# A change to a kernel

A Trainium2 kernel in raw Bass. Each change is traced through the code before it is run; then its result is given, and at the end why.

## The inputs

The reference program's inputs, by name, type and shape:

~~~text
x: float32 [32, 112, 256]
ctx_1024: float32 [32, 375, 256]
g_xattn: float32 [1]
g_ffn: float32 [1]
L0_xattn_Wq: float32 [64, 256]
L0_xattn_bq: float32 [64]
L0_xattn_Wk: float32 [64, 256]
L0_xattn_bk: float32 [64]
L0_xattn_Wv: float32 [256, 256]
L0_xattn_bv: float32 [256]
L0_ffn_Wr: float32 [256, 8]
L0_ffn_norm_w: float32 [8, 256]
L0_ffn_Wg: float32 [8, 256, 512]
L0_ffn_Wu: float32 [8, 256, 512]
L0_ffn_Wd: float32 [8, 512, 256]
L0_ffn_f_norm: float32 [256]
L0_ffn_fWg: float32 [256, 128]
L0_ffn_fWu: float32 [256, 128]
L0_ffn_fWd: float32 [128, 256]
~~~

## The kernel

This version passes the check below. Parts that the changes do not touch are left out, as marked.

~~~python
import numpy as np
import concourse.bass as bass
from concourse import mybir
from contextlib import ExitStack
F32 = mybir.dt.float32
F32R = mybir.dt.float32r
I32 = mybir.dt.int32
U32 = mybir.dt.uint32
ALU = mybir.AluOpType
ACT = mybir.ActivationFunctionType
AX = mybir.AxisListType
B, S, H, C = 32, 112, 256, 375
KC = C // 3
QK = 64
E, F, FB = 8, 512, 128
E2 = E + 2
CAP = 1024
N = B * S
G = 4
UNIT = 256
COLS = E * CAP // 128
FCOLS = 32
TABLE = COLS + FCOLS
UNITS = 48
PAY = 272
W_FB, W_INV, W_NONE = H + E, H + E + 1, H + E + 2
DUMMY = UNIT
LN_EPS, RMS_EPS = 1e-5, 1e-6
class Chain:
    def __init__(self, engine, sem):
        self.engine, self.sem, self.n = engine, sem, 0
    def put(self, ins):
        ins.then_inc(self.sem, 1)
        self.n += 1
    def link(self, ins):
        self.put(ins)
        self.engine.wait_ge(self.sem, self.n)
    def wait(self):
        self.engine.wait_ge(self.sem, self.n)
    def restart(self):
        if self.n:
            self.engine.wait_ge(self.sem, self.n)
            self.engine.sem_clear(self.sem)
            self.n = 0
def settle(engine, sem):
    engine.sem_inc(sem, 1)
class Counts:
    def __init__(self, engine, j):
        self.engine, self.j, self.kept = engine, j, {}
    def __call__(self, a, c):
        if isinstance(self.j, int):
            return a * self.j + c
        if (a, c) not in self.kept:
            self.kept[a, c] = self.engine.snap(self.j * a + c)
        return self.kept[a, c]
    def wait(self, sem, a, c):
        v = self(a, c)
        if not isinstance(v, int) or v > 0:
            self.engine.wait_ge(sem, v)
def build(nc, x, ctx_rows, g2, wqT, bq, wkT, bk, wvT, bv, wr, norms, wg, wu, wd, fwg, fwu, fwd, out):
    stack = ExitStack()
    with stack:
        def sb(name, shape, dt=F32):
            return stack.enter_context(nc.sbuf_tensor(name, shape, dt))
        def sem(name):
            return stack.enter_context(nc.semaphore(name))
        payload = nc.dram_tensor("payload", [N, PAY], F32).ap()
        ident = sb("ident", [128, 128])
        before = sb("before", [S, S])
# ... lines 70 to 153 left out
        cum_i = sb("cum_i", [128, E + 2], I32)
        step8 = sb("step8", [128, E])
        begun = sb("begun", [128, UNITS, E + 1])
        ucol3 = sb("ucol3", [128, UNITS, E])
        ucol_f = sb("ucol_f", [128, UNITS])
        ucol = sb("ucol", [128, UNITS], I32)
        uhot = sb("uhot", [128, UNITS, E + 1])
        raw_g = sb("raw_g", [128, 2, F])
        raw_u = sb("raw_u", [128, 2, F])
        raw_d = sb("raw_d", [128, 4, H])
        raw_n = sb("raw_n", [128, 2])
        wg_sb = [sb(f"wg_sb{q}", [128, 2, 2, F], F32R) for q in range(2)]
        wu_sb = [sb(f"wu_sb{q}", [128, 2, 2, F], F32R) for q in range(2)]
        wd_sb = [sb(f"wd_sb{q}", [128, 2, 4, H], F32R) for q in range(2)]
        gidx_now = sb("gidx_now", [128, 2], I32)
        sidx_now = sb("sidx_now", [128, 2], I32)
        sidx_u = sb("sidx_u", [128, UNITS, 2], I32)
# ... lines 171 to 182 left out
        bank = [stack.enter_context(nc.psum_tensor(f"bank{i}", [128, 512], F32)) for i in range(8)]
# ... lines 184 to 188 left out
        r_tab = ps_r[:, 128:128 + TABLE]
        r_tot = ps_s[:, 0:E + 2]
        names = ("const_in wts_in w_aff c_gp c_dve c_tanh dve_own act_own pool_own "
                 "st1 rs1_ok y_ok yT_ps c0_ps c1_ps yT_ok c0_ok c1_ok kp_ps qp_ps kp_ok qp_ok s_ps z_ok "
                 "av_ps av_ok o_ps x1_ok st2 rs3_ok h_ok base_ok zs_ok inv_ok inv_rd hT_ps hT_ok lg_ps lg_ok "
                 "top_ok ex_ok pos_ps pos_rd cnt2_ok pos2_ps pos2_rd wd_ok lc_ok hlo_ok hot_ok carried tab_ps tab_ok ext_out "
                 "tot_ps plan_ok rows_ok fill_out raw_gu raw_dn gu_hi gu_split wd_hi wd_split gT_ps gT_hi gT_ok wi_ok hw_ok yo_ok yo_free "
                 "dn_ps settled").split()
        s = {n: sem(n) for n in names}
        x_in = [sem(f"x_in{i}") for i in range(4)]
        ctx_in = [sem(f"ctx_in{i}") for i in range(4)]
        h_out = [sem(f"h_out{i}") for i in range(2)]
        base_out = [sem(f"base_out{i}") for i in range(2)]
        hg_in = [sem(f"hg_in{i}") for i in range(2)]
        added = [sem(f"added{i}") for i in range(2)]
        gate_ps = [sem(f"gate_ps{i}") for i in range(4)]
        up_ps = [sem(f"up_ps{i}") for i in range(4)]
        gel_ok = [sem(f"gel_ok{i}") for i in range(4)]
        prod_ok = [sem(f"prod_ok{i}") for i in range(4)]
        hi_ok = [sem(f"hi_ok{i}") for i in range(4)]
        act_ok = [sem(f"act_ok{i}") for i in range(4)]
        LAST = B // G - 1
        N_CONST = 8
        def groups(engine, body, between=None, before_tail=None, first=0, loop=(2, 7), last=LAST + 3):
            for j in range(first, loop[0]):
                body(j)
            if between:
                between()
            with engine.Fori(loop[0], loop[1]) as j:
                body(j)
            if before_tail:
                before_tail()
            for j in range(loop[1], last):
                body(j)
        def there(j, k, off):
            return not isinstance(j, int) or 0 <= G * j + k + off < B
        def group_there(j, off):
            return not isinstance(j, int) or 0 <= j + off <= LAST
        block = stack.enter_context(nc.Block())
        @block.sync
        def _(sp):
            with nc.allow_non_contiguous_dma(reason="small constants"):
                sp.dma_start(gates[:], g2.rearrange("(o a) -> o a", o=1).to_broadcast([128, 2])).then_inc(s["const_in"], 16)
                sp.dma_start(bq_sb[:], bq.rearrange("(p o) -> p o", o=1)).then_inc(s["const_in"], 16)
                sp.dma_start(bk_sb[:], bk.rearrange("(p o) -> p o", o=1)).then_inc(s["const_in"], 16)
                sp.dma_start(bv_sb[:], bv.rearrange("(o a) -> o a", o=1).to_broadcast([KC, H])).then_inc(s["const_in"], 16)
            sp.dma_start(wv_sb[:], wvT.rearrange("(k p) d -> p k d", p=128)).then_inc(s["const_in"], 16)
            def load_x(row, slot):
                sp.dma_start(x_sb[:, slot, :], x[bass.ds(row, S), :]).then_inc(x_in[slot], 16)
            def load_ctx(ctx_row, slot):
                sp.dma_start(ctx_sb[0:S, slot],
                             ctx_rows[bass.ds(ctx_row, 3 * S), :].rearrange("(p c) d -> p c d", c=3)).then_inc(ctx_in[slot], 16)
                sp.dma_start(ctx_sb[S:KC, slot],
                             ctx_rows[bass.ds(ctx_row + 3 * S, C - 3 * S), :].rearrange("(p c) d -> p c d", c=3)).then_inc(ctx_in[slot], 16)
            load_x(0, 0)
            load_ctx(0, 0)
            sp.dma_start(wq_sb[:], wqT.rearrange("(k p) d -> p k d", p=128)).then_inc(s["const_in"], 16)
            sp.dma_start(wk_sb[:], wkT.rearrange("(k p) d -> p k d", p=128)).then_inc(s["const_in"], 16)
            sp.dma_start(wr_sb[:], wr.rearrange("(k p) d -> p k d", p=128)).then_inc(s["const_in"], 16)
            load_x(S, 1)
            load_ctx(C, 1)
            load_x(2 * S, 2)
            load_ctx(2 * C, 2)
            sp.wait_ge(s["c_gp"], 1)
            sp.dma_start(out[N:N + DUMMY, :].rearrange("(p c) d -> p (c d)", c=2), zeros[:]).then_inc(s["fill_out"], 16)
            def load_gate_up(src_g, src_u, src_n, width):
                sp.dma_start(raw_g[:, :, 0:width], src_g).then_inc(s["raw_gu"], 16)
                sp.dma_start(raw_u[:, :, 0:width], src_u).then_inc(s["raw_gu"], 16)
                with nc.allow_non_contiguous_dma(reason="8 B of a norm's weights per row"):
                    sp.dma_start(raw_n[:], src_n).then_inc(s["raw_gu"], 16)
            def expert_gate_up(e):
                load_gate_up(wg[bass.ds(e, 1)].rearrange("o (k p) f -> p (o k) f", p=128),
                             wu[bass.ds(e, 1)].rearrange("o (k p) f -> p (o k) f", p=128),
                             norms[:, bass.ds(e, 1), :].rearrange("p o k -> p (o k)"), F)
            def expert_down(e):
                sp.dma_start(raw_d[:], wd[bass.ds(e, 1)].rearrange("o (k p) d -> p (o k) d", p=128)).then_inc(s["raw_dn"], 16)
            def steps(j):
                n = Counts(sp, j)
                for k in range(4):
                    if there(j, k, 3):
                        n.wait(s["av_ps"], 4, k)
                        load_ctx(G * C * j + (k + 3) * C, (k + 3) % 4)
                        n.wait(s["x1_ok"], 4, k)
                        load_x(G * S * j + (k + 3) * S, (k + 3) % 4)
                    if there(j, k, -1):
                        row = G * S * j + (k - 1) * S
                        p = (k - 1) % 2
                        n.wait(s["h_ok"], 4, k)
                        sp.dma_start(payload[bass.ds(row, S), 0:H], h_sb[:, p, :]).then_inc(h_out[p], 16)
                        n.wait(s["base_ok"], 4, k)
                        sp.dma_start(out[bass.ds(row, S), :], base[:, p, :]).then_inc(base_out[p], 16)
                    if k == 0 and group_there(j, -2):
                        n.wait(s["wd_ok"], 1, -1)
                        with nc.allow_non_contiguous_dma(reason="64 B of weights per token"):
                            sp.dma_start(payload[bass.ds(G * S * (j - 2), G * S), H:PAY].rearrange("(g p) c -> p g c", g=G),
                                         extra[:]).then_inc(s["ext_out"], 16)
            def weights(e):
                if not isinstance(e, int) or e > 0:
                    sp.wait_ge(s["gu_split"], e)
                expert_gate_up(e)
                if not isinstance(e, int) or e > 0:
                    sp.wait_ge(s["wd_split"], e)
                expert_down(e)
            steps(0)
            weights(0)
            groups(sp, steps, before_tail=lambda: weights(1), first=1)
            with sp.Fori(2, E) as e:
                weights(e)
            sp.wait_ge(s["gu_split"], E)
            load_gate_up(fwg.rearrange("(k p) f -> p k f", p=128), fwu.rearrange("(k p) f -> p k f", p=128), norms[:, E, :], FB)
            sp.wait_ge(s["wd_split"], E)
            sp.dma_start(raw_d[:, 0, :], fwd).then_inc(s["raw_dn"], 16)
            for p in range(2):
                sp.wait_ge(base_out[p], 16 * B // 2)
        @block.gpsimd
        def _(pool):
            own = Chain(pool, s["pool_own"])
            gp = nc.gpsimd
# ... lines 307 to 323 left out
            pool.sem_inc(s["yo_free"], 1)
            pool.sem_inc(s["dn_ps"], 1)
            pool.wait_ge(s["c_tanh"], 3)
            def steps(j):
                n = Counts(pool, j)
                for k in range(4):
                    if there(j, k, 2):
                        p = k % 2
                        n.wait(s["st1"], 4, k + 3)
                        settle(pool, s["settled"])
                        own.link(gp.tensor_scalar(arg1[:, p, :], mv1[:, p, 1:2], 1.0, LN_EPS, ALU.mult, ALU.add))
                        gp.tensor_tensor(rs1[:, p, :], arg1[:, p, :], exph[:], ALU.pow).then_inc(s["rs1_ok"], 1)
                    if there(j, k, 0):
                        n.wait(s["z_ok"], 4, k + 1)
                        n.wait(s["o_ps"], 4, k)
                        own.link(gp.tensor_tensor(zs[:], z_sb[:, k % 2, 0, :], z_sb[:, k % 2, 1, :], ALU.add))
                        gp.tensor_tensor(zs[:], zs[:], z_sb[:, k % 2, 2, :], ALU.add).then_inc(s["zs_ok"], 1)
                    if there(j, k, -1):
                        p = (k - 1) % 2
                        n.wait(s["st2"], 4, k)
                        settle(pool, s["settled"])
                        own.link(gp.tensor_scalar(arg3[:, p, 0:1], mv2[:, p, 1:2], 1.0 + RMS_EPS, RMS_EPS * LN_EPS, ALU.mult, ALU.add))
                        gp.tensor_tensor(rs3[:, p, 0:1], arg3[:, p, 0:1], exph[:], ALU.pow).then_inc(s["rs3_ok"], 1)
                        own.link(gp.tensor_scalar(arg3[:, p, 1:2], mv2[:, p, 1:2], 1.0, LN_EPS, ALU.mult, ALU.add))
                        own.link(gp.tensor_tensor(rs3[:, p, 1:2], arg3[:, p, 1:2], exph[:], ALU.pow))
                        n.wait(s["rs3_ok"], 4, k)
                        own.put(gp.tensor_tensor(rs3[:, p, 2:3], arg3[:, p, 0:1], rs3[:, p, 0:1], ALU.mult))
                        own.put(gp.tensor_tensor(ab[:, p, 2:3], mv2[:, p, 0:1], rs3[:, p, 1:2], ALU.mult))
                        own.link(gp.tensor_scalar(ab[:, p, 0:1], rs3[:, p, 1:2], tg[0:S, 1:2], 1.0, ALU.mult, ALU.add))
                        own.link(gp.tensor_scalar(ab[:, p, 1:2], ab[:, p, 2:3], tg[0:S, 1:2], -1.0, ALU.mult, ALU.mult))
                        n.wait(s["inv_rd"], 4, k - 2)
                        gp.tensor_tensor(inv_t[:, p, :], rs3[:, p, 1:2], rs3[:, p, 2:3], ALU.mult).then_inc(s["inv_ok"], 1)
                        n.wait(base_out[p], 32, 16 * ((k - 1) // 2))
                        settle(pool, s["settled"])
                        gp.tensor_scalar(base[:, p, :], x1[:, p, :], ab[:, p, 0:1], ab[:, p, 1:2], ALU.mult, ALU.add).then_inc(s["base_ok"], 1)
                own.restart()
# ... lines 360 to 364 left out
            groups(pool, steps)
            pool.wait_ge(s["plan_ok"], 1)
            pool.wait_ge(s["ext_out"], 16 * (B // G))
            pool.wait_ge(s["fill_out"], 16)
            for p in range(2):
                pool.wait_ge(h_out[p], 16 * B // 2)
# ... lines 371 to 387 left out
            def scatter(u):
                pool.wait_ge(s["yo_ok"], pool.snap(u + 2))
                own.link(gp.tensor_copy(sidx_now[:], sidx_u[:, bass.ds(u, 1), :].rearrange("p o c -> p (o c)")))
                for i in range(2):
                    gp.indirect_dma_start(out=out, out_offset=bass.IndirectOffsetOnAxis(ap=sidx_now[:, i:i + 1], axis=0),
                                          in_=yo[:, i, :], in_offset=None, compute_op=ALU.add).then_inc(added[i], 16)
# ... lines 394 to 406 left out
                pool.sem_inc(s["yo_free"], 1)
                own.restart()
            scatter(n_units - 1)
            for i in range(2):
                pool.wait_ge(added[i], pool.snap(n_units * 16))
                pool.wait_ge(hg_in[i], pool.snap(n_units * 16 + 32))
        @block.scalar
        def _(act_e):
            sc = nc.scalar
            act_e.wait_ge(s["const_in"], 16 * N_CONST)
            sc.activation(tg[:], gates[:], ACT.Tanh).then_inc(s["c_tanh"], 1)
            act_e.wait_ge(s["c_tanh"], 1)
            sc.activation(wv_sb[:], wv_sb[:], ACT.Copy, scale=tg[:, 0:1]).then_inc(s["c_tanh"], 1)
            sc.activation(bv_sb[:], bv_sb[:], ACT.Copy, scale=tg[0:KC, 0:1]).then_inc(s["c_tanh"], 1)
            def head(n, k, off):
                c = k + off + 1
                n.wait(s["c0_ps"], 4, c)
                sc.activation(ctxT[:, 0, :], ps_c0[:, 0:C], ACT.Copy).then_inc(s["c0_ok"], 1)
                n.wait(s["c1_ps"], 4, c)
                sc.activation(ctxT[:, 1, :], ps_c1[:, 0:C], ACT.Copy).then_inc(s["c1_ok"], 1)
                n.wait(s["yT_ps"], 4, c)
                sc.activation(yT[:], ps_q[:, 0:2 * S].rearrange("p (k q) -> p k q", k=2), ACT.Copy).then_inc(s["yT_ok"], 1)
            def proj(n, k, off):
                c = k + off + 1
                n.wait(s["kp_ps"], 4, c)
                sc.activation(kpT[:], ps_k[0:QK, 0:C], ACT.Identity, bias=bk_sb[:]).then_inc(s["kp_ok"], 1)
                n.wait(s["qp_ps"], 4, c)
                sc.activation(qpT[:], ps_q[0:QK, 2 * S:3 * S], ACT.Identity, bias=bq_sb[:]).then_inc(s["qp_ok"], 1)
            def hot_rows(n, part):
                size = 3
# ... lines 437 to 442 left out
                sc.activation(hot_lo[:, part * size:(part + 1) * size, :], off[:, part * size:(part + 1) * size, :],
                              ACT.Relu, scale=-1.0, bias=ones[0:S, 0:1]).then_inc(s["hlo_ok"], 1)
            def steps(j):
                n = Counts(act_e, j)
                for k in range(4):
                    if there(j, k, 0):
                        n.wait(s["s_ps"], 4, k + 1)
                        n.wait(s["zs_ok"], 4, k - 1)
                        sc.activation(z_sb[:, k % 2], ps_s[0:KC, 0:3 * S].rearrange("p (c q) -> p c q", c=3),
                                      ACT.Sigmoid, scale=1.0 / float(np.sqrt(QK))).then_inc(s["z_ok"], 1)
                    if there(j, k, -2):
                        n.wait(s["hT_ps"], 4, k - 1)
                        sc.activation(hT[:], ps_v[:, 2 * S:4 * S].rearrange("p (k q) -> p k q", k=2), ACT.Copy).then_inc(s["hT_ok"], 1)
                    if k == 2 and group_there(j, -1):
                        n.wait(s["top_ok"], 1, 0)
                        sc.activation(sg[:, 0, :], expo[:], ACT.Sigmoid)
                        sc.activation(sg[:, 1, :], expo[:], ACT.Sigmoid, scale=-1.0).then_inc(s["ex_ok"], 1)
                    if k < 2 and group_there(j, -2):
                        hot_rows(n, 3 * k)
                    if there(j, k, 0):
                        n.wait(s["av_ps"], 4, k + 1)
                        sc.activation(avT[:], ps_v[:, 0:2 * S].rearrange("p (k q) -> p k q", k=2), ACT.Copy).then_inc(s["av_ok"], 1)
                    if k == 0 and group_there(j, -2):
                        hot_rows(n, 1)
                    if there(j, k, 1):
                        proj(n, k, 1)
                    if k == 0 and group_there(j, -2):
                        hot_rows(n, 2)
                    if there(j, k, 2):
                        head(n, k, 2)
            n = Counts(act_e, 0)
            head(n, -2, 2)
            proj(n, -1, 1)
            head(n, -1, 2)
            def split_gate_up(q, count):
                act_e.wait_ge(s["raw_gu"], count(48))
                for k in range(2):
                    sc.activation(wg_sb[q][:, 0, k, :], raw_g[:, k, :], ACT.Copy, scale=raw_n[:, k:k + 1])
                    last = sc.activation(wu_sb[q][:, 0, k, :], raw_u[:, k, :], ACT.Copy, scale=raw_n[:, k:k + 1])
                last.then_inc(s["gu_hi"], 1)
            def split_down(q, count):
                act_e.wait_ge(s["raw_dn"], count(16))
                sc.activation(wd_sb[q][:, 0], raw_d[:], ACT.Copy).then_inc(s["wd_hi"], 1)
            def split_first():
                split_gate_up(0, lambda m: m)
                split_down(0, lambda m: m)
            groups(act_e, steps, between=split_first)
            act_e.wait_ge(s["plan_ok"], 1)
            def next_hT(u1):
                act_e.wait_ge(s["gT_ps"], u1)
                sc.activation(hgT[:, 0, :], bank[0][:], ACT.Copy).then_inc(s["gT_hi"], 1)
            def unit(g, ft):
                g1 = act_e.snap(g + 1)
                def upper(f):
                    act_e.wait_ge(prod_ok[f], g1)
                    sc.activation(act[:, 0, f, :], prod[:, f, :], ACT.Copy).then_inc(hi_ok[f], 1)
                for f in range(ft):
                    act_e.wait_ge(gate_ps[f], g1)
                    sc.activation(gel[:, f, :], bank[1 + f % 2][:, 0:UNIT], ACT.Gelu).then_inc(gel_ok[f], 1)
                    if f > 0:
                        upper(f - 1)
                upper(ft - 1)
                next_hT(act_e.snap(g + 2))
            next_hT(1)
            with act_e.Fori(0, E // 2) as i2:
                for q in range(2):
                    lo = act_e.value_load(cum_i[0:1, bass.ds(i2 * 2 + q, 1)], min_val=0, max_val=UNITS - 3)
                    hi = act_e.value_load(cum_i[0:1, bass.ds(i2 * 2 + (q + 1), 1)], min_val=1, max_val=UNITS - 3)
                    count = lambda m: act_e.snap(i2 * (2 * m) + (q + 2) * m)
                    act_e.wait_ge(s["dn_ps"], act_e.snap(lo + 1))
                    split_gate_up(1 - q, count)
                    with act_e.Fori(lo, hi) as g:
                        unit(g, 4)
                    split_down(1 - q, count)
            lo = act_e.value_load(cum_i[0:1, E:E + 1], min_val=E, max_val=UNITS - 3)
            hi = act_e.value_load(cum_i[0:1, E + 1:E + 2], min_val=E + 1, max_val=UNITS - 3)
            with act_e.Fori(lo, hi) as g:
                unit(g, 1)
        @block.vector
        def _(dve):
            own = Chain(dve, s["dve_own"])
            v = nc.vector
            dve.sem_inc(s["yo_ok"], 1)
# ... lines 526 to 536 left out
            def stats1(n, k, off):
                slot, p = (k + off) % 4, (k + off) % 2
                n.wait(x_in[slot], 16, 16 * ((k + off) // 4 + 1))
                own.link(v.bn_stats(stat1[:, p, :], x_sb[:, slot, :]))
                v.bn_aggr(mv1[:, p, :], stat1[:, p, :]).then_inc(s["st1"], 1)
            def normal1(n, k, off):
                slot, p = (k + off) % 4, (k + off) % 2
                n.wait(s["rs1_ok"], 4, k + off + 1)
                n.wait(s["yT_ps"], 4, k + off - 1)
                v.tensor_scalar(y_sb[:, p, :], x_sb[:, slot, :], mv1[:, p, 0:1], rs1[:, p, :],
                                ALU.subtract, ALU.mult).then_inc(s["y_ok"], 1)
            def top2():
                rev = rev8[:].unsqueeze(1).to_broadcast([S, G, E])
# ... lines 550 to 566 left out
            def carry_on(total, counts, n_e, ok_sem, n):
                own.link(v.tensor_reduce(out=csum[:, 0:n_e], in_=counts[:].bitcast(F32).rearrange("p g e -> p e g"), axis=AX.X, op=ALU.add))
                own.link(v.tensor_tensor(total[:, 0:n_e], total[:, 0:n_e].bitcast(F32), csum[:, 0:n_e], ALU.add))
            def one_pos(n, src, psem, rsem, dst):
                n.wait(s[psem], 1, 0)
                v.tensor_tensor(pm[:], oh[:], src.unsqueeze(2).to_broadcast([S, G, 2, E]), ALU.mult).then_inc(s[rsem], 1)
                n.wait(s[rsem], 1, 0)
                own.link(v.tensor_reduce(out=dst, in_=pm[:], axis=AX.X, op=ALU.add))
# ... lines 575 to 591 left out
            def weights(n):
                n.wait(s["ex_ok"], 1, 0)
                own.link(v.reciprocal(ex[:], sg[:, 1, :]))
                own.link(v.tensor_tensor(ex[:], ex[:], sg[:, 0, :], ALU.mult))
                exv = ex[:].rearrange("p (g e) -> p g e", e=E)
                own.put(v.tensor_tensor(wnum[:], exv, cnt2[:, :, 0:E].bitcast(F32), ALU.mult))
                own.link(v.tensor_reduce(out=den[:, 0, :], in_=exv, axis=AX.X, op=ALU.add))
                own.link(v.reciprocal(den[:, 1, :], den[:, 0, :]))
                own.link(v.tensor_scalar(den[:, 0, :], den[:, 1, :], tg[0:S, 1:2], None, ALU.mult))
                v.tensor_tensor(extra[:, :, 0:E], wnum[:], den[:, 0, :].unsqueeze(2).to_broadcast([S, G, E]),
                                ALU.mult).then_inc(s["wd_ok"], 1)
# ... lines 603 to 610 left out
            def add_table(n):
                n.wait(s["tab_ps"], 1, -1)
                v.tensor_tensor(table[:], table[:], r_tab, ALU.add).then_inc(s["tab_ok"], 1)
            def next_ids(n):
                own.link(v.tensor_scalar(ids[:], ids[:], float(G * S), None, ALU.add))
            def steps(j):
                n = Counts(dve, j)
                tail = isinstance(j, int) and j > LAST
                for k in range(4):
# ... lines 620 to 644 left out
                    if there(j, k, -1):
                        n.wait(s["rs3_ok"], 4, k)
                        n.wait(h_out[p], 32, 16 * ((k - 1) // 2))
                        v.tensor_scalar(h_sb[:, p, :], x1[:, p, :], mv2[:, p, 0:1], rs3[:, p, 0:1],
                                        ALU.subtract, ALU.mult).then_inc(s["h_ok"], 1)
                    if k == 2 and group_there(j, -1):
                        carry_on(carry, cnt, E, None, n)
# ... lines 652 to 680 left out
            n = Counts(dve, 0)
            stats1(n, -2, 2)
            stats1(n, -1, 2)
            normal1(n, -2, 2)
            normal1(n, -1, 2)
            own.restart()
            def split_gate_up(q, count):
                dve.wait_ge(s["gu_hi"], count)
                for k in range(2):
                    own.put(v.scalar_tensor_tensor(wg_sb[q][:, 1, k, :], raw_g[:, k, :], raw_n[:, k:k + 1],
                                                   wg_sb[q][:, 0, k, :].bitcast(F32), ALU.mult, ALU.subtract))
                    last = v.scalar_tensor_tensor(wu_sb[q][:, 1, k, :], raw_u[:, k, :], raw_n[:, k:k + 1],
                                                  wu_sb[q][:, 0, k, :].bitcast(F32), ALU.mult, ALU.subtract)
                    if k == 0:
                        own.put(last)
                own.wait()
                last.then_inc(s["gu_split"], 1)
            def split_down(q, count):
                dve.wait_ge(s["wd_hi"], count)
                v.tensor_tensor(wd_sb[q][:, 1], raw_d[:], wd_sb[q][:, 0].bitcast(F32), ALU.subtract).then_inc(s["wd_split"], 1)
            def split_first():
                split_gate_up(0, 1)
                split_down(0, 1)
                own.restart()
            groups(dve, steps, between=split_first, last=LAST + 2)
            dve.wait_ge(s["tot_ps"], 1)
            own.link(v.tensor_scalar(tot_i[:], r_tot[:, 0:E + 1], float(UNIT - 1), None, ALU.add))
            own.link(v.tensor_single_scalar(tot_i[:], tot_i[:], 8, ALU.logical_shift_right))
            own.link(v.tensor_scalar(nun[:], tot_i[:], 1.0, None, ALU.max))
            own.put(v.memset(cum[:], 0.0))
            own.wait()
# ... lines 712 to 720 left out
            dve.sem_inc(s["plan_ok"], 1)
# ... lines 722 to 731 left out
            dve.sem_inc(s["rows_ok"], 1)
            def weights_of(u, u16):
                for i in range(2):
                    dve.wait_ge(hg_in[i], u16)
                own.link(v.tensor_tensor(w9[:], hg[:, :, H:W_FB + 1], uhot[:, bass.ds(u, 1), :].to_broadcast([128, 2, E + 1]), ALU.mult))
                own.put(v.tensor_reduce(out=w_next[:], in_=w9[:], axis=AX.X, op=ALU.add))
                own.link(v.tensor_reduce(out=w_exp[:], in_=w9[:, :, 0:E], axis=AX.X, op=ALU.add))
                v.tensor_tensor(wi_next[:], w_exp[:], hg[:, :, W_INV], ALU.mult).then_inc(s["wi_ok"], 1)
            def next_hT(u1):
                dve.wait_ge(s["gT_hi"], u1)
                v.tensor_tensor(hgT[:, 1, :], bank[0][:], hgT[:, 0, :].bitcast(F32), ALU.subtract).then_inc(s["gT_ok"], 1)
            def unit(g, ft):
                g1 = dve.snap(g + 1)
                g2 = dve.snap(g + 2)
                def product(f):
                    dve.wait_ge(gel_ok[f], g1)
                    dve.wait_ge(up_ps[f], g1)
                    v.tensor_tensor(prod[:, f, :], gel[:, f, :], bank[3 + f % 2][:, 0:UNIT], ALU.mult).then_inc(prod_ok[f], 1)
                def lower(f):
                    dve.wait_ge(hi_ok[f], g1)
                    v.tensor_tensor(act[:, 1, f, :], prod[:, f, :], act[:, 0, f, :].bitcast(F32), ALU.subtract).then_inc(act_ok[f], 1)
                for f in range(ft):
                    product(f)
                    if f > 0:
                        lower(f - 1)
                    if f == min(2, ft - 1):
                        weights_of(g + 1, dve.snap(g * 16 + 32))
                lower(ft - 1)
                next_hT(g2)
                dve.wait_ge(s["yo_free"], g1)
                dve.wait_ge(s["hw_ok"], g1)
                dve.wait_ge(s["dn_ps"], g2)
                par = dve.snap(g & 1)
                for i in range(2):
                    ins = v.scalar_tensor_tensor(yo[:, i, :], bank[5 + i][:, 0:H], w_now[:, i:i + 1],
                                                 hw[:, bass.ds(par * 2 + i, 1), :].rearrange("p o d -> p (o d)"), ALU.mult, ALU.add)
                    if i == 0:
                        own.put(ins)
                        own.wait()
                ins.then_inc(s["yo_ok"], 1)
                dve.wait_ge(s["yo_ok"], g2)
                own.put(v.tensor_copy(w_now[:], w_next[:]))
                own.restart()
            weights_of(0, 16)
            own.link(v.tensor_copy(w_now[:], w_next[:]))
            own.restart()
            next_hT(1)
            with dve.Fori(0, E // 2) as i2:
                for q in range(2):
                    lo = dve.value_load(cum_i[0:1, bass.ds(i2 * 2 + q, 1)], min_val=0, max_val=UNITS - 3)
                    hi = dve.value_load(cum_i[0:1, bass.ds(i2 * 2 + (q + 1), 1)], min_val=1, max_val=UNITS - 3)
                    count = dve.snap(i2 * 2 + (q + 2))
                    split_gate_up(1 - q, count)
                    own.restart()
                    with dve.Fori(lo, hi) as g:
                        unit(g, 4)
                    split_down(1 - q, count)
            lo = dve.value_load(cum_i[0:1, E:E + 1], min_val=E, max_val=UNITS - 3)
            hi = dve.value_load(cum_i[0:1, E + 1:E + 2], min_val=E + 1, max_val=UNITS - 3)
            with dve.Fori(lo, hi) as g:
                unit(g, 1)
        @block.tensor
        def _(pe):
            t = nc.tensor
            def mm(o, l, r, first, last):
                return t.matmul(o, l, r, start=first, stop=last)
            def transposes(n, k, off):
# ... lines 799 to 828 left out
            def table_part(n):
# ... lines 830 to 833 left out
                last.then_inc(s["tab_ps"], 1)
            def steps(j):
                n = Counts(pe, j)
                tail = isinstance(j, int) and j == LAST + 1
                for k in range(4):
# ... lines 839 to 869 left out
                    if k > 0 and group_there(j, -2 if k == 1 else -1):
                        n.wait(s["lg_ok"], 4, min(k - 2, B - 4 * j) if isinstance(j, int) else k - 2)
                    if k == 1 and group_there(j, -2) and not tail:
                        table_part(n)
                    if k == 2 and group_there(j, -1):
                        ranks(n, r_pos, cnt, carry, E, "top_ok", "pos_ps")
                    if k == 3 and group_there(j, -1):
                        ranks(n, r_pos2, cnt2, carry2, E2, "cnt2_ok", "pos2_ps")
                        if tail:
                            pe.wait_ge(s["carried"], 1)
                            mm(r_tot[:, 0:E + 1], ones[0:S, :], carry2[:, 0:E + 1].bitcast(F32), True, True).then_inc(s["tot_ps"], 1)
                    if there(j, k, 1):
                        projections(n, k, 1)
# ... lines 883 to 894 left out
                    if tail and k == 1:
                        pe.wait_ge(s["lg_ok"], B)
                        table_part(n)
                        pe.wait_ge(s["tab_ok"], LAST)
                    if there(j, k, 2):
                        transposes(n, k, 2)
            pe.wait_ge(s["c_dve"], 1)
            pe.wait_ge(s["c_tanh"], 3)
            n = Counts(pe, 0)
            transposes(n, -2, 2)
            projections(n, -1, 1)
            transposes(n, -1, 2)
            groups(pe, steps)
            pe.wait_ge(s["plan_ok"], 1)
            def next_hT(u16):
                for i in range(2):
                    pe.wait_ge(hg_in[i], u16)
                    for h in range(2):
                        last = t.transpose(bank[0][:, h * UNIT + i * 128:h * UNIT + (i + 1) * 128],
                                           hg[:, i, h * 128:(h + 1) * 128], ident[:])
                last.then_inc(s["gT_ps"], 1)
            def unit(g, e1, ft, q):
                g1 = pe.snap(g + 1)
                parts = ((0, 0), (0, 1), (1, 0))
                pe.wait_ge(s["gT_ok"], g1)
                for f in range(ft):
                    for w, bk_, done, read in ((wg_sb[q], bank[1 + f % 2], gate_ps[f], gel_ok), (wu_sb[q], bank[3 + f % 2], up_ps[f], prod_ok)):
                        if f >= 2:
                            pe.wait_ge(read[f - 2], g1)
                        for h in range(2):
                            for a, b in parts:
                                last = mm(bk_[:, 0:UNIT], w[:, a, h, f * 128:(f + 1) * 128], hgT[:, b, h * UNIT:(h + 1) * UNIT],
                                          h == 0 and (a, b) == (0, 0), h == 1 and (a, b) == (1, 0))
                        last.then_inc(done, 1)
                pe.wait_ge(s["yo_ok"], g1)
                pe.wait_ge(s["wd_split"], e1)
                for f in range(ft):
                    pe.wait_ge(act_ok[f], g1)
                    for i in range(2):
                        for a, b in parts:
                            last = mm(bank[5 + i][:, 0:H], act[:, a, f, i * 128:(i + 1) * 128], wd_sb[q][:, b, f, :],
                                      f == 0 and (a, b) == (0, 0), f == ft - 1 and (a, b) == (1, 0))
                    if f == ft - 1:
                        last.then_inc(s["dn_ps"], 1)
                    if f == 0:
                        next_hT(pe.snap(g * 16 + 32))
            next_hT(16)
            with pe.Fori(0, E // 2) as i2:
                for q in range(2):
                    lo = pe.value_load(cum_i[0:1, bass.ds(i2 * 2 + q, 1)], min_val=0, max_val=UNITS - 3)
                    hi = pe.value_load(cum_i[0:1, bass.ds(i2 * 2 + (q + 1), 1)], min_val=1, max_val=UNITS - 3)
                    e1 = pe.snap(i2 * 2 + (q + 1))
                    pe.wait_ge(s["gu_split"], e1)
                    settle(pe, s["settled"])
                    with pe.Fori(lo, hi) as g:
                        unit(g, e1, 4, q)
            lo = pe.value_load(cum_i[0:1, E:E + 1], min_val=E, max_val=UNITS - 3)
            hi = pe.value_load(cum_i[0:1, E + 1:E + 2], min_val=E + 1, max_val=UNITS - 3)
            pe.wait_ge(s["gu_split"], E + 1)
            settle(pe, s["settled"])
            with pe.Fori(lo, hi) as g:
                unit(g, E + 1, 1, 0)
def kernel(**inputs):
    import numpy as _np
    import concourse.bacc as _bacc
    from concourse.bass_utils import run_bass_kernel_spmd as _run
    a = {k: _np.asarray(v) for k, v in inputs.items()}
    norms = _np.concatenate([a["L0_ffn_norm_w"], a["L0_ffn_f_norm"][None]], 0)
    arrays = {
        "x": a["x"].reshape(N, H),
        "ctx_rows": a["ctx_1024"].reshape(B * C, H),
        "g2": _np.concatenate([a["g_xattn"], a["g_ffn"]]),
        "wqT": a["L0_xattn_Wq"].T, "bq": a["L0_xattn_bq"],
        "wkT": a["L0_xattn_Wk"].T, "bk": a["L0_xattn_bk"],
        "wvT": a["L0_xattn_Wv"].T, "bv": a["L0_xattn_bv"],
        "wr": a["L0_ffn_Wr"],
        "norms": norms.reshape(E + 1, 2, 128).transpose(2, 0, 1),
        "wg": a["L0_ffn_Wg"], "wu": a["L0_ffn_Wu"], "wd": a["L0_ffn_Wd"],
        "fwg": a["L0_ffn_fWg"], "fwu": a["L0_ffn_fWu"], "fwd": a["L0_ffn_fWd"],
    }
    arrays = {k: _np.ascontiguousarray(v) for k, v in arrays.items()}
    nc = _bacc.Bacc("TRN2", target_bir_lowering=False, num_devices=1)
    args = [nc.dram_tensor(k, v.shape, mybir.dt.from_np(v.dtype), kind="ExternalInput").ap() for k, v in arrays.items()]
    out = nc.dram_tensor("out", [N + DUMMY, H], F32, kind="ExternalOutput").ap()
    build(nc, *args, out)
    r = _run(nc, [arrays], core_ids=[0])
    return r.results[0]["out"][:N].reshape(B, S, H)
~~~

## The check

Each version is built for the chip and then run in the instruction-level simulator with its race detector on. The run must end, and the outputs must be finite and agree with the reference within bounds. A version can fail by a data race, a semaphore race, a deadlock, NaN or inf, wrong values, a read of memory that it has not written, or a refusal by the build. The simulator fills memory that was never written with NaN and refuses most reads of bytes that still belong to an earlier tile.

## Change 1, to the kernel above

~~~diff
--- before.py
+++ after.py
@@ -158,10 +158,10 @@
         ucol_f = sb("ucol_f", [128, UNITS])
         ucol = sb("ucol", [128, UNITS], I32)
         uhot = sb("uhot", [128, UNITS, E + 1])
-        raw_g = sb("raw_g", [128, 2, F])
-        raw_u = sb("raw_u", [128, 2, F])
-        raw_d = sb("raw_d", [128, 4, H])
-        raw_n = sb("raw_n", [128, 2])
+        raw_g = [sb(f"raw_g{q}", [128, 2, F]) for q in range(2)]
+        raw_u = [sb(f"raw_u{q}", [128, 2, F]) for q in range(2)]
+        raw_d = [sb(f"raw_d{q}", [128, 4, H]) for q in range(2)]
+        raw_n = [sb(f"raw_n{q}", [128, 2]) for q in range(2)]
         wg_sb = [sb(f"wg_sb{q}", [128, 2, 2, F], F32R) for q in range(2)]
         wu_sb = [sb(f"wu_sb{q}", [128, 2, 2, F], F32R) for q in range(2)]
         wd_sb = [sb(f"wd_sb{q}", [128, 2, 4, H], F32R) for q in range(2)]
@@ -192,7 +192,7 @@
                  "st1 rs1_ok y_ok yT_ps c0_ps c1_ps yT_ok c0_ok c1_ok kp_ps qp_ps kp_ok qp_ok s_ps z_ok "
                  "av_ps av_ok o_ps x1_ok st2 rs3_ok h_ok base_ok zs_ok inv_ok inv_rd hT_ps hT_ok lg_ps lg_ok "
                  "top_ok ex_ok pos_ps pos_rd cnt2_ok pos2_ps pos2_rd wd_ok lc_ok hlo_ok hot_ok carried tab_ps tab_ok ext_out "
-                 "tot_ps plan_ok rows_ok fill_out raw_gu raw_dn gu_hi gu_split wd_hi wd_split gT_ps gT_hi gT_ok wi_ok hw_ok yo_ok yo_free "
+                 "tot_ps plan_ok rows_ok fill_out first_hi piece_hi rest_hi split_ok act_split gT_ps gT_hi gT_ok wi_ok hw_ok yo_ok yo_free "
                  "dn_ps settled").split()
         s = {n: sem(n) for n in names}
         x_in = [sem(f"x_in{i}") for i in range(4)]
@@ -204,6 +204,7 @@
         gate_ps = [sem(f"gate_ps{i}") for i in range(4)]
         up_ps = [sem(f"up_ps{i}") for i in range(4)]
         gel_ok = [sem(f"gel_ok{i}") for i in range(4)]
+        raw_in = [sem(f"raw_in{q}") for q in range(2)]
         prod_ok = [sem(f"prod_ok{i}") for i in range(4)]
         hi_ok = [sem(f"hi_ok{i}") for i in range(4)]
         act_ok = [sem(f"act_ok{i}") for i in range(4)]
@@ -224,6 +225,9 @@
             return not isinstance(j, int) or 0 <= G * j + k + off < B
         def group_there(j, off):
             return not isinstance(j, int) or 0 <= j + off <= LAST
+        def first_quarter(engine, lo, hi):
+            n = engine.snap((hi - lo) & 7)
+            return engine.snap((n - (n >> 2)) & 3)
         block = stack.enter_context(nc.Block())
         @block.sync
         def _(sp):
@@ -251,17 +255,17 @@
             load_ctx(2 * C, 2)
             sp.wait_ge(s["c_gp"], 1)
             sp.dma_start(out[N:N + DUMMY, :].rearrange("(p c) d -> p (c d)", c=2), zeros[:]).then_inc(s["fill_out"], 16)
-            def load_gate_up(src_g, src_u, src_n, width):
-                sp.dma_start(raw_g[:, :, 0:width], src_g).then_inc(s["raw_gu"], 16)
-                sp.dma_start(raw_u[:, :, 0:width], src_u).then_inc(s["raw_gu"], 16)
+            def load(q, src_g, src_u, src_n, src_d, width, rows):
+                sp.dma_start(raw_g[q][:, :, 0:width], src_g).then_inc(raw_in[q], 16)
+                sp.dma_start(raw_u[q][:, :, 0:width], src_u).then_inc(raw_in[q], 16)
+                sp.dma_start(raw_d[q][:, 0:rows, :], src_d).then_inc(raw_in[q], 16)
                 with nc.allow_non_contiguous_dma(reason="8 B of a norm's weights per row"):
-                    sp.dma_start(raw_n[:], src_n).then_inc(s["raw_gu"], 16)
-            def expert_gate_up(e):
-                load_gate_up(wg[bass.ds(e, 1)].rearrange("o (k p) f -> p (o k) f", p=128),
-                             wu[bass.ds(e, 1)].rearrange("o (k p) f -> p (o k) f", p=128),
-                             norms[:, bass.ds(e, 1), :].rearrange("p o k -> p (o k)"), F)
-            def expert_down(e):
-                sp.dma_start(raw_d[:], wd[bass.ds(e, 1)].rearrange("o (k p) d -> p (o k) d", p=128)).then_inc(s["raw_dn"], 16)
+                    sp.dma_start(raw_n[q][:], src_n).then_inc(raw_in[q], 16)
+            def load_expert(e, q):
+                load(q, wg[bass.ds(e, 1)].rearrange("o (k p) f -> p (o k) f", p=128),
+                     wu[bass.ds(e, 1)].rearrange("o (k p) f -> p (o k) f", p=128),
+                     norms[:, bass.ds(e, 1), :].rearrange("p o k -> p (o k)"),
+                     wd[bass.ds(e, 1)].rearrange("o (k p) d -> p (o k) d", p=128), F, 4)
             def steps(j):
                 n = Counts(sp, j)
                 for k in range(4):
@@ -282,22 +286,18 @@
                         with nc.allow_non_contiguous_dma(reason="64 B of weights per token"):
                             sp.dma_start(payload[bass.ds(G * S * (j - 2), G * S), H:PAY].rearrange("(g p) c -> p g c", g=G),
                                          extra[:]).then_inc(s["ext_out"], 16)
-            def weights(e):
-                if not isinstance(e, int) or e > 0:
-                    sp.wait_ge(s["gu_split"], e)
-                expert_gate_up(e)
-                if not isinstance(e, int) or e > 0:
-                    sp.wait_ge(s["wd_split"], e)
-                expert_down(e)
             steps(0)
-            weights(0)
-            groups(sp, steps, before_tail=lambda: weights(1), first=1)
-            with sp.Fori(2, E) as e:
-                weights(e)
-            sp.wait_ge(s["gu_split"], E)
-            load_gate_up(fwg.rearrange("(k p) f -> p k f", p=128), fwu.rearrange("(k p) f -> p k f", p=128), norms[:, E, :], FB)
-            sp.wait_ge(s["wd_split"], E)
-            sp.dma_start(raw_d[:, 0, :], fwd).then_inc(s["raw_dn"], 16)
+            load_expert(0, 0)
+            steps(1)
+            load_expert(1, 1)
+            groups(sp, steps, first=2)
+            with sp.Fori(1, E // 2) as i:
+                for q in range(2):
+                    sp.wait_ge(s["split_ok"], sp.snap(2 * i + (q - 1)))
+                    load_expert(sp.snap(2 * i + q), q)
+            sp.wait_ge(s["split_ok"], E - 1)
+            load(0, fwg.rearrange("(k p) f -> p k f", p=128), fwu.rearrange("(k p) f -> p k f", p=128), norms[:, E, :],
+                 fwd.rearrange("(k p) d -> p k d", p=128), FB, 1)
             for p in range(2):
                 sp.wait_ge(base_out[p], 16 * B // 2)
         @block.gpsimd
@@ -474,24 +474,21 @@
             head(n, -2, 2)
             proj(n, -1, 1)
             head(n, -1, 2)
-            def split_gate_up(q, count):
-                act_e.wait_ge(s["raw_gu"], count(48))
+            def upper_parts(q, cols, f):
                 for k in range(2):
-                    sc.activation(wg_sb[q][:, 0, k, :], raw_g[:, k, :], ACT.Copy, scale=raw_n[:, k:k + 1])
-                    last = sc.activation(wu_sb[q][:, 0, k, :], raw_u[:, k, :], ACT.Copy, scale=raw_n[:, k:k + 1])
-                last.then_inc(s["gu_hi"], 1)
-            def split_down(q, count):
-                act_e.wait_ge(s["raw_dn"], count(16))
-                sc.activation(wd_sb[q][:, 0], raw_d[:], ACT.Copy).then_inc(s["wd_hi"], 1)
+                    sc.activation(wg_sb[q][:, 0, k, cols], raw_g[q][:, k, cols], ACT.Copy, scale=raw_n[q][:, k:k + 1])
+                    sc.activation(wu_sb[q][:, 0, k, cols], raw_u[q][:, k, cols], ACT.Copy, scale=raw_n[q][:, k:k + 1])
+                return sc.activation(wd_sb[q][:, 0, f, :], raw_d[q][:, f, :], ACT.Copy)
             def split_first():
-                split_gate_up(0, lambda m: m)
-                split_down(0, lambda m: m)
+                act_e.wait_ge(raw_in[0], 64)
+                upper_parts(0, slice(0, F), slice(0, 4)).then_inc(s["first_hi"], 1)
             groups(act_e, steps, between=split_first)
             act_e.wait_ge(s["plan_ok"], 1)
             def next_hT(u1):
                 act_e.wait_ge(s["gT_ps"], u1)
                 sc.activation(hgT[:, 0, :], bank[0][:], ACT.Copy).then_inc(s["gT_hi"], 1)
-            def unit(g, ft):
+            own = Chain(act_e, s["act_split"])
+            def unit(g, ft, lo=None, q=None):
                 g1 = act_e.snap(g + 1)
                 def upper(f):
                     act_e.wait_ge(prod_ok[f], g1)
@@ -499,6 +496,9 @@
                 for f in range(ft):
                     act_e.wait_ge(gate_ps[f], g1)
                     sc.activation(gel[:, f, :], bank[1 + f % 2][:, 0:UNIT], ACT.Gelu).then_inc(gel_ok[f], 1)
+                    if f == 0 and ft > 1:
+                        r = act_e.snap((g - lo) & 3)
+                        upper_parts(1 - q, bass.ds(r * 128, 128), bass.ds(r, 1)).then_inc(s["piece_hi"], 1)
                     if f > 0:
                         upper(f - 1)
                 upper(ft - 1)
@@ -506,14 +506,18 @@
             next_hT(1)
             with act_e.Fori(0, E // 2) as i2:
                 for q in range(2):
-                    lo = act_e.value_load(cum_i[0:1, bass.ds(i2 * 2 + q, 1)], min_val=0, max_val=UNITS - 3)
+                    if q == 0:
+                        lo = act_e.value_load(cum_i[0:1, bass.ds(i2 * 2, 1)], min_val=0, max_val=UNITS - 3)
                     hi = act_e.value_load(cum_i[0:1, bass.ds(i2 * 2 + (q + 1), 1)], min_val=1, max_val=UNITS - 3)
-                    count = lambda m: act_e.snap(i2 * (2 * m) + (q + 2) * m)
+                    act_e.wait_ge(raw_in[1 - q], act_e.snap(i2 * 64 + (q + 1) * 64))
                     act_e.wait_ge(s["dn_ps"], act_e.snap(lo + 1))
-                    split_gate_up(1 - q, count)
                     with act_e.Fori(lo, hi) as g:
-                        unit(g, 4)
-                    split_down(1 - q, count)
+                        unit(g, 4, lo, q)
+                    with act_e.Fori(first_quarter(act_e, lo, hi), 4) as r:
+                        own.put(upper_parts(1 - q, bass.ds(r * 128, 128), bass.ds(r, 1)))
+                        own.restart()
+                    act_e.sem_inc(s["rest_hi"], 1)
+                    lo = hi
             lo = act_e.value_load(cum_i[0:1, E:E + 1], min_val=E, max_val=UNITS - 3)
             hi = act_e.value_load(cum_i[0:1, E + 1:E + 2], min_val=E + 1, max_val=UNITS - 3)
             with act_e.Fori(lo, hi) as g:
@@ -684,24 +688,19 @@
             normal1(n, -2, 2)
             normal1(n, -1, 2)
             own.restart()
-            def split_gate_up(q, count):
-                dve.wait_ge(s["gu_hi"], count)
+            def lower_gate_up(q, cols):
                 for k in range(2):
-                    own.put(v.scalar_tensor_tensor(wg_sb[q][:, 1, k, :], raw_g[:, k, :], raw_n[:, k:k + 1],
-                                                   wg_sb[q][:, 0, k, :].bitcast(F32), ALU.mult, ALU.subtract))
-                    last = v.scalar_tensor_tensor(wu_sb[q][:, 1, k, :], raw_u[:, k, :], raw_n[:, k:k + 1],
-                                                  wu_sb[q][:, 0, k, :].bitcast(F32), ALU.mult, ALU.subtract)
-                    if k == 0:
-                        own.put(last)
-                own.wait()
-                last.then_inc(s["gu_split"], 1)
-            def split_down(q, count):
-                dve.wait_ge(s["wd_hi"], count)
-                v.tensor_tensor(wd_sb[q][:, 1], raw_d[:], wd_sb[q][:, 0].bitcast(F32), ALU.subtract).then_inc(s["wd_split"], 1)
+                    for w, raw in ((wg_sb[q], raw_g[q]), (wu_sb[q], raw_u[q])):
+                        own.put(v.scalar_tensor_tensor(w[:, 1, k, cols], raw[:, k, cols], raw_n[q][:, k:k + 1],
+                                                       w[:, 0, k, cols].bitcast(F32), ALU.mult, ALU.subtract))
+            def lower_down(q, f):
+                own.put(v.tensor_tensor(wd_sb[q][:, 1, f, :], raw_d[q][:, f, :], wd_sb[q][:, 0, f, :].bitcast(F32), ALU.subtract))
             def split_first():
-                split_gate_up(0, 1)
-                split_down(0, 1)
+                dve.wait_ge(s["first_hi"], 1)
+                lower_gate_up(0, slice(0, F))
+                lower_down(0, slice(0, 4))
                 own.restart()
+                dve.sem_inc(s["split_ok"], 1)
             groups(dve, steps, between=split_first, last=LAST + 2)
             dve.wait_ge(s["tot_ps"], 1)
             own.link(v.tensor_scalar(tot_i[:], r_tot[:, 0:E + 1], float(UNIT - 1), None, ALU.add))
@@ -740,7 +739,7 @@
             def next_hT(u1):
                 dve.wait_ge(s["gT_hi"], u1)
                 v.tensor_tensor(hgT[:, 1, :], bank[0][:], hgT[:, 0, :].bitcast(F32), ALU.subtract).then_inc(s["gT_ok"], 1)
-            def unit(g, ft):
+            def unit(g, ft, lo=None, q=None):
                 g1 = dve.snap(g + 1)
                 g2 = dve.snap(g + 2)
                 def product(f):
@@ -754,10 +753,16 @@
                     product(f)
                     if f > 0:
                         lower(f - 1)
+                    if f == 1:
+                        r = dve.snap((g - lo) & 3)
+                        dve.wait_ge(s["piece_hi"], g1)
+                        lower_gate_up(1 - q, bass.ds(r * 128, 128))
                     if f == min(2, ft - 1):
                         weights_of(g + 1, dve.snap(g * 16 + 32))
                 lower(ft - 1)
                 next_hT(g2)
+                if ft > 1:
+                    lower_down(1 - q, bass.ds(r, 1))
                 dve.wait_ge(s["yo_free"], g1)
                 dve.wait_ge(s["hw_ok"], g1)
                 dve.wait_ge(s["dn_ps"], g2)
@@ -778,14 +783,19 @@
             next_hT(1)
             with dve.Fori(0, E // 2) as i2:
                 for q in range(2):
-                    lo = dve.value_load(cum_i[0:1, bass.ds(i2 * 2 + q, 1)], min_val=0, max_val=UNITS - 3)
+                    if q == 0:
+                        lo = dve.value_load(cum_i[0:1, bass.ds(i2 * 2, 1)], min_val=0, max_val=UNITS - 3)
                     hi = dve.value_load(cum_i[0:1, bass.ds(i2 * 2 + (q + 1), 1)], min_val=1, max_val=UNITS - 3)
-                    count = dve.snap(i2 * 2 + (q + 2))
-                    split_gate_up(1 - q, count)
-                    own.restart()
                     with dve.Fori(lo, hi) as g:
-                        unit(g, 4)
-                    split_down(1 - q, count)
+                        unit(g, 4, lo, q)
+                    dve.wait_ge(s["rest_hi"], dve.snap(i2 * 2 + (q + 1)))
+                    settle(dve, s["settled"])
+                    with dve.Fori(first_quarter(dve, lo, hi), 4) as r:
+                        lower_gate_up(1 - q, bass.ds(r * 128, 128))
+                        lower_down(1 - q, bass.ds(r, 1))
+                        own.restart()
+                    dve.sem_inc(s["split_ok"], 1)
+                    lo = hi
             lo = dve.value_load(cum_i[0:1, E:E + 1], min_val=E, max_val=UNITS - 3)
             hi = dve.value_load(cum_i[0:1, E + 1:E + 2], min_val=E + 1, max_val=UNITS - 3)
             with dve.Fori(lo, hi) as g:
@@ -913,7 +923,7 @@
                         last = t.transpose(bank[0][:, h * UNIT + i * 128:h * UNIT + (i + 1) * 128],
                                            hg[:, i, h * 128:(h + 1) * 128], ident[:])
                 last.then_inc(s["gT_ps"], 1)
-            def unit(g, e1, ft, q):
+            def unit(g, ft, q):
                 g1 = pe.snap(g + 1)
                 parts = ((0, 0), (0, 1), (1, 0))
                 pe.wait_ge(s["gT_ok"], g1)
@@ -927,7 +937,6 @@
                                           h == 0 and (a, b) == (0, 0), h == 1 and (a, b) == (1, 0))
                         last.then_inc(done, 1)
                 pe.wait_ge(s["yo_ok"], g1)
-                pe.wait_ge(s["wd_split"], e1)
                 for f in range(ft):
                     pe.wait_ge(act_ok[f], g1)
                     for i in range(2):
@@ -941,19 +950,20 @@
             next_hT(16)
             with pe.Fori(0, E // 2) as i2:
                 for q in range(2):
-                    lo = pe.value_load(cum_i[0:1, bass.ds(i2 * 2 + q, 1)], min_val=0, max_val=UNITS - 3)
+                    if q == 0:
+                        lo = pe.value_load(cum_i[0:1, bass.ds(i2 * 2, 1)], min_val=0, max_val=UNITS - 3)
                     hi = pe.value_load(cum_i[0:1, bass.ds(i2 * 2 + (q + 1), 1)], min_val=1, max_val=UNITS - 3)
-                    e1 = pe.snap(i2 * 2 + (q + 1))
-                    pe.wait_ge(s["gu_split"], e1)
+                    pe.wait_ge(s["split_ok"], pe.snap(i2 * 2 + (q + 1)))
                     settle(pe, s["settled"])
                     with pe.Fori(lo, hi) as g:
-                        unit(g, e1, 4, q)
+                        unit(g, 4, q)
+                    lo = hi
             lo = pe.value_load(cum_i[0:1, E:E + 1], min_val=E, max_val=UNITS - 3)
             hi = pe.value_load(cum_i[0:1, E + 1:E + 2], min_val=E + 1, max_val=UNITS - 3)
-            pe.wait_ge(s["gu_split"], E + 1)
+            pe.wait_ge(s["split_ok"], E + 1)
             settle(pe, s["settled"])
             with pe.Fori(lo, hi) as g:
-                unit(g, E + 1, 1, 0)
+                unit(g, 1, 0)
 def kernel(**inputs):
     import numpy as _np
     import concourse.bacc as _bacc
~~~

### Trace

1. The diff, in order.
 - `raw_g`, `raw_u`, `raw_d`, `raw_n` become two SBUF slots each. Growth is 4+4+4 KiB and 8 bytes per partition.
 - Semaphores: six names go (`raw_gu raw_dn gu_hi gu_split wd_hi wd_split`). `first_hi piece_hi rest_hi split_ok act_split` and `raw_in[0..1]` come.
 - `first_quarter` computes a start index from `hi - lo`.
 - SP: `load(q, ...)` issues four DMAs on `raw_in[q]`. Experts 0 and 1 load early, experts 2..7 and the fallback behind `split_ok`.
 - ACT: `upper_parts` writes the upper halves of `wg_sb/wu_sb/wd_sb[q]`, one quarter per unit, then a rest loop.
 - DVE: `lower_gate_up` and `lower_down` write the lower halves in each unit, then a rest loop and `split_ok`.
 - PE: the `wd_split` and `gu_split` waits become `split_ok`.
 - All engines: `lo = hi` replaces a second `value_load`.

2. Space and operands. The full SBUF total includes left-out declarations, so it cannot be formed. Semaphores go up by one net. A quarter `bass.ds(r * 128, 128)` with r in 0..3 ends at 512 = F, and `bass.ds(r, 1)` stays within 4 rows. `wd_sb[q][:, 0, ds(r,1), :]` and `raw_d[q][:, ds(r,1), :]` are both [128,1,256]. The fallback `raw_d[0][:, 0:1, :]` matches `fwd` as [128,1,256]. All these operands are in SBUF and legal for ACT and DVE.

3. `first_quarter` by hand: n = (hi-lo)&7, result (n-(n>>2))&3. n=1 gives 1, 2 gives 2, 3 gives 3. n=4 gives (4-1)&3 = 3, 5 gives 0, 6 gives 1, 7 gives 2, and 0 (eight units) gives 0. Is any quarter skipped? Units do quarters 0..min(n,4)-1, and the start is never above n, so coverage is complete. The loop is never empty, and for n=4 quarter 3 is done a second time, with the same values.

4. SP against the consumers. Loads 0 and 1 need no wait, as their slots are fresh. In the loop, i=1, q=0 waits `split_ok` 1, made after `split_first` has used slot 0. i=1, q=1 waits 2, made after the first expert pass has split expert 1 from slot 1. i=3, q=1 waits 6. The fallback waits E-1 = 7, made after expert 6 is split. ACT waits `raw_in[1-q] >= i2*64 + (q+1)*64`. At i2=0, q=0 that is raw_in[1]>=64, the first load. At i2=0, q=1 it is raw_in[0]>=128, loads 0 and 2. At i2=3, q=1 it is raw_in[0]>=320, the loads of experts 0, 2, 4, 6 and the fallback. A slot's next load is issued only after its previous one was consumed, so only one load's four DMAs count toward each multiple of 64. The Trainium skill ("DMA: Bandwidth & Descriptors") warns against sharing a semaphore between in-flight DMAs when an intermediate count is waited for; here the full 64 is waited for. The counts agree.

5. Columns 128.. of the fallback slot and rows 1..3 of `raw_d[0]` hold expert 6's data, which was written. The results there are not read, since PE runs `unit(g, 1, 0)`. This closes.

6. Overwrite of weights in use. ACT writes slot 1-q after `dn_ps >= lo+1`. Pool gives 1 and units 0..lo-1 give lo, so the previous expert's last down matmul in that slot is complete. DVE writes the lower half only after `piece_hi >= g1`, which is later. PE reads the slot after `split_ok >= i2*2+q+1`: split_first gives 1 and each pass adds 1. `dve.sem_inc(s["split_ok"], 1)` follows `own.restart()`, which waits on every `own.put`. This closes.

7. Deadlock in the new in-unit wait. DVE waits `piece_hi >= g1` after product(1). ACT raises it at f=0, after `gate_ps[0]`, and needs no DVE product first. PE's gate for f=2 waits `gel_ok[0]`, which precedes `upper_parts`. There is no cycle. `own` on ACT counts one put per rest iteration, waits 1 and clears; on DVE there are five puts, a wait for 5 and a clear, and `unit` ends with `own.restart()`. The loop-carried counts start at 0.

8. Rewrites within the unit loop. For n<=4 none occur there. For n>=5, ACT in unit g would rewrite the quarter that DVE read in unit g-4. `gate_ps[0] >= g+1` needs PE past unit g-1, whose `yo_ok >= g` implies that DVE unit g-2 has finished. Those lower parts lie before `own.wait()` and the last `yo` write. This is ordered.

9. Rewrites in the rest loop. Question: with n=4 the rest loop starts at quarter 3, the quarter that the last unit (r = 3&3 = 3) just handled. Is DVE finished with it?
 - Gate and up: DVE's `lower_gate_up` in unit hi-1 is issued after product(1) and before product(3). ACT's `upper(3)` waits `prod_ok[3] >= g1`, and the VectorE queue is strict FIFO, so the reads of `wg_sb[1-q][:,0,..]` precede ACT's rest writes.
 - Down: DVE's order at the end of the unit is `lower(ft - 1)`, `next_hT(g2)`, then `lower_down(1 - q, bass.ds(r, 1))`. The last reads `wd_sb[1-q][:, 0, 3, :]`. Here `next_hT(g2)` waits `gT_hi >= g2`, which ACT raises in its own `next_hT(g + 2)`, the last line of its unit.

10. What ACT does after that `gT_hi`: the unit loop ends, `first_quarter` is register arithmetic, and the rest loop at r=3 issues four activations and then `sc.activation(wd_sb[q][:, 0, f, :], raw_d[q][:, f, :], ACT.Copy)` with q being 1-q and f row 3. No wait lies between. The first wait is `own.restart()`, on ACT's own semaphore, after the write. On DVE, `lower_down` sits behind a 512-column subtract out of PSUM and has no semaphore that ACT waits on. So ACT's write of `wd_sb[1-q][:,0,3,:]` and DVE's read of the same bytes are ordered in neither direction. The overview page of the Trainium skill says that engines run in parallel and synchronise only through semaphores.

11. Does n>=4 occur? There are 3584 tokens with two experts each, hence 7168 assignments over 8 experts, 896 on average. `tot_i` is (count+255)>>8, and three units hold at most 768. 8*768 = 6144 is below 7168, so some expert's count before any cap exceeds 768. With CAP = 1024 the count used is at most 1024 and likely still above 768, giving four units. The overflow code is left out, but a cap at 1024 likely leaves such an expert at n=4. Were n to reach 5, 6 or 7 instead, the last quarter (0, 1, 2) would again equal the start. Only n in 1..3 avoids the overlap: start n lies above the last quarter n-1.

12. The values match, since ACT rewrites the same bits, so no wrong number would show. The detector judges ordering and not values, however. The DVE rest loop itself is safe: it waits `rest_hi`, raised after ACT's chain.

13. Weighing: loads, counts, coverage and PE ordering hold. The one fault is the unordered pair on `wd_sb[1-q][:,0,3,:]`, between ACT's rest loop and DVE's late `lower_down`. It is met in the first expert pass with four units, whatever the schedule. An SBUF overflow cannot be ruled out from the printed lines but has no evidence. The forecast is a data race.

Verdict before the run: it fails with a data race (chance of passing: 10 in 100).

### Result

The version failed with a data race.

~~~text
RaceCondition: Single-core race (core 0)
WRITE(wd_sb1) without proper synchronization with prior op READ(wd_sb1) which is DVE instruction #988, but this WRITE is only synchronized with DVE instructions through #984.
Prior Instruction I-2978 : DVE TensorTensor out=[dt.float32r@wd_sb1_set:R[DVE_tmp_2991][[2048, 128], [1, 256]]] in=[dt.float32@raw_d1_set:R[DVE_tmp_2983][[1024, 128], [1, 256]], dt.float32@wd_sb1_set:R[DVE_tmp_2985][[2048, 128], [1, 256]]] op=AluOpType.subtract  update:S[dve_own]++1
Current Instruction I-1778 : ACT Activation out=[dt.float32r@wd_sb1_set:R[Activation_tmp_1776][[2048, 128], [1, 256]]] in=[dt.float32@raw_d1_set:R[Activation_tmp_1774][[1024, 128], [1, 256]], 0, 1, 0] func=ActivationFunctionType.Copy  update:S[act_split]++1
~~~

## Trying a fix

Steps 9 and 10 found this. I-2978 is the in-unit `lower_down` reading `wd_sb1`; I-1778, counted on `act_split`, is the rest loop's write. DVE #988 lies beyond the #984 that ACT is ordered after. The read must precede `product(3)`, whose `prod_ok[3]` ACT already awaits.

~~~diff
--- before.py
+++ after.py
@@ -757,4 +757,5 @@
                         r = dve.snap((g - lo) & 3)
                         dve.wait_ge(s["piece_hi"], g1)
+                        lower_down(1 - q, bass.ds(r, 1))
                         lower_gate_up(1 - q, bass.ds(r * 128, 128))
                     if f == min(2, ft - 1):
@@ -762,6 +763,4 @@
                 lower(ft - 1)
                 next_hT(g2)
-                if ft > 1:
-                    lower_down(1 - q, bass.ds(r, 1))
                 dve.wait_ge(s["yo_free"], g1)
                 dve.wait_ge(s["hw_ok"], g1)
~~~

`piece_hi` sits on the down copy, the last of the quarter's activations, so the early read has its data. `upper(3)` waits for `prod_ok[3]`, now later in the DVE queue than the read, as for gate and up. The five puts per unit remain, all before `own.wait()`, and the fallback with `ft` 1 still skips them. No semaphore or space is added. The remaining risk is a fault in later passes that the race hid. Chance of passing: 87 in 100.

The patched version passed the check.

The patch moves only the in-unit `lower_down`, so the pass bears out that its read was the one reported, and the printed order fits: counted from `product(3)` as #984, the in-unit `lower_down` was #988. "Must precede `product(3)`" is too strong: a semaphore counted on that read would also do. The patch cures the fault and keeps the change; `lower_down` merely loses its place behind `next_hT(g2)`. The patched version was not run on a chip.

## Why change 1 failed

The rule is the overview's in the Trainium skill: engines synchronise only through semaphores, so ACT's repeated write of a row needs a wait that covers DVE's last read of it. In the passing kernel each slot was split once per expert, so no row was repeated.

On a chip the rewrite puts identical bits there, since `raw_d` is unchanged until `split_ok`; by the code only the checker objects (not run).

The trace in hindsight. Steps 9 and 10 decided it. Step 1 is false in "All engines: `lo = hi` replaces a second `value_load`": the diff does so on ACT, DVE and PE only. These recounts hold: starts 1, 2, 3, 3, 0, 1, 2, 0; 7168 assignments, 896 on average; `raw_in[0]` 320; five DVE puts. Step 11 rests on left-out lines: it names the overflow code, but two experts per token also stands in `top2`. The first run shows that the overlap occurs. The space doubt of steps 2 and 13 is settled, since the failing version built and ran as far as the race, and the patched version passed.

To carry over. When work is cut into pieces across loop trips and a clean-up loop may repeat the last piece, check that the writer waits for the other engine's last read of that piece, even when the rewritten values are equal.
